# Splitting the weighted output evacuation of the tail tiles between ScalarE and VectorE, with a moved hidden-state transpose

A Trainium2 kernel in raw Bass, reviewed for correctness before it was run.

## The reference

~~~python
import numpy as np
import jax
import jax.numpy as jnp
def _softmax(x, axis=-1):
    return jax.nn.softmax(x, axis=axis)
def _gelu(x):
    return jax.nn.gelu(x, approximate=True)
def _silu(x):
    return jax.nn.silu(x)
def _sigmoid(x):
    return jax.nn.sigmoid(x)
def _layernorm(x, axis=-1, eps=1e-05):
    m = jnp.mean(x, axis=axis, keepdims=True)
    v = jnp.var(x, axis=axis, keepdims=True)
    return (x - m) / jnp.sqrt(v + eps)
def _scatter_add(tgt, idx, src, axis=0):
    return tgt.at[idx].add(src)
def _segment_sum(src, seg, n):
    return jax.ops.segment_sum(src, seg, n)
kernel_name = 'mk_adaln_ffn_d1_seqx_r4_e369a4'
def setup_inputs(seed: int=0):
    np.random.seed(seed)
    _w = jnp.asarray
    def _rec_inputs():
        import jax
        import jax.numpy as jnp
        _rk = jax.random.key(seed)
        x = -0.000125 + 0.9999 * jax.random.normal(jax.random.fold_in(_rk, 1), (4, 512, 512), jnp.float32)
        _lenS = 512 - jax.random.randint(jax.random.fold_in(_rk, 7), (4,), 0, max(1, 512 // 4) + 1, jnp.int32)
        _lenS2 = 512 - jax.random.randint(jax.random.fold_in(_rk, 8), (4,), 0, max(1, 512 // 4) + 1, jnp.int32)
        itok_B_0_3 = jax.random.randint(jax.random.fold_in(_rk, 11), (4,), 0, 4, jnp.int32)
        return (x, itok_B_0_3)
    x, itok_B_0_3 = _rec_inputs()
    def _L0_cond_setup():
        import jax, jax.numpy as jnp
        import numpy as np
        B, S, D_IN, D_OUT, R, E = (8, 512, 512, 512, 16, 4)
        key = jax.random.key(seed)
        ks = jax.random.split(key, 7)
        x = jax.random.normal(ks[0], (B, S, D_IN), dtype=jnp.float32)
        W_base = jax.random.normal(ks[1], (D_OUT, D_IN), dtype=jnp.float32) * 0.02
        Wt = jax.random.normal(ks[2], (D_IN, D_IN), dtype=jnp.float32) * 0.02
        A = jax.random.normal(ks[3], (E, R, D_IN), dtype=jnp.float32) * 0.02
        B_w = jax.random.normal(ks[4], (E, D_OUT, R), dtype=jnp.float32) * 0.02
        Wp = jax.random.normal(ks[5], (D_OUT, D_OUT), dtype=jnp.float32) * 0.02
        scaling = jnp.ones((E,), dtype=jnp.float32)
        adapter_idx = jax.random.randint(ks[6], (B,), 0, E)
        return {'x': x, 'W_base': W_base, 'Wt': Wt, 'A': A, 'B_w': B_w, 'Wp': Wp, 'scaling': scaling, 'adapter_idx': adapter_idx}
    _L0_cond_all = _L0_cond_setup()
    _L0_cond_in = {k: v for k, v in _L0_cond_all.items() if k in ('W_base', 'Wt', 'A', 'B_w', 'Wp', 'scaling')}
    del _L0_cond_all
    def _L0_ffn_setup():
        import jax, jax.numpy as jnp
        import numpy as np
        HIDDEN = 512
        INTER = 352
        NUM_EXPERTS = 16
        TOP_K = 2
        BATCH, SEQ = (2, 512)
        key = jax.random.key(seed)
        ks = jax.random.split(key, 5)
        scale_h = 1.0 / np.sqrt(HIDDEN)
        scale_i = 1.0 / np.sqrt(INTER)
        return {'hidden_states': jax.random.normal(ks[0], (BATCH, SEQ, HIDDEN), jnp.float32), 'gate_w': jax.random.normal(ks[1], (NUM_EXPERTS, HIDDEN), jnp.float32) * scale_h, 'w_gate': jax.random.normal(ks[2], (NUM_EXPERTS, INTER, HIDDEN), jnp.float32) * scale_h, 'w_up': jax.random.normal(ks[3], (NUM_EXPERTS, INTER, HIDDEN), jnp.float32) * scale_h, 'w_down': jax.random.normal(ks[4], (NUM_EXPERTS, HIDDEN, INTER), jnp.float32) * scale_i}
    _L0_ffn_all = _L0_ffn_setup()
    _L0_ffn_in = {k: v for k, v in _L0_ffn_all.items() if k in ('gate_w', 'w_gate', 'w_up', 'w_down')}
    del _L0_ffn_all
    return {'x': x, 'itok_B_0_3': itok_B_0_3, 'L0_cond_W_base': _L0_cond_in['W_base'], 'L0_cond_Wt': _L0_cond_in['Wt'], 'L0_cond_A': _L0_cond_in['A'], 'L0_cond_B_w': _L0_cond_in['B_w'], 'L0_cond_Wp': _L0_cond_in['Wp'], 'L0_cond_scaling': _L0_cond_in['scaling'], 'L0_ffn_gate_w': _L0_ffn_in['gate_w'], 'L0_ffn_w_gate': _L0_ffn_in['w_gate'], 'L0_ffn_w_up': _L0_ffn_in['w_up'], 'L0_ffn_w_down': _L0_ffn_in['w_down']}
def reference(x, itok_B_0_3, L0_cond_W_base, L0_cond_Wt, L0_cond_A, L0_cond_B_w, L0_cond_Wp, L0_cond_scaling, L0_ffn_gate_w, L0_ffn_w_gate, L0_ffn_w_up, L0_ffn_w_down):
    import jax
    import jax.numpy as jnp
    def _L0_cond_ref(x, W_base, Wt, A, B_w, Wp, scaling, adapter_idx):
        import jax, jax.numpy as jnp
        import numpy as np
        B, S, D_IN, D_OUT, R, E = (8, 512, 512, 512, 16, 4)
        base = jnp.einsum('bsi,oi->bso', x, W_base)
        h = jnp.einsum('bsi,ji->bsj', x, Wt)
        Ab = A[adapter_idx]
        Bb = B_w[adapter_idx]
        sc = scaling[adapter_idx]
        z = jnp.einsum('bsj,brj->bsr', h, Ab)
        l = jnp.einsum('bsr,bor->bso', z, Bb)
        lora_out = jnp.einsum('bso,po->bsp', l, Wp) * sc[:, None, None]
        return base + lora_out
    def _L0_ffn_ref(hidden_states, gate_w, w_gate, w_up, w_down):
        import jax, jax.numpy as jnp
        import numpy as np
        HIDDEN = 512
        INTER = 352
        NUM_EXPERTS = 16
        TOP_K = 2
        BATCH, SEQ = (2, 512)
        B, S, H = hidden_states.shape
        E = gate_w.shape[0]
        x = hidden_states.reshape(-1, H)
        T = x.shape[0]
        logits = jnp.dot(x.astype(jnp.float32), gate_w.astype(jnp.float32).T)
        probs = jax.nn.softmax(logits, axis=-1)
        topk_w, topk_idx = jax.lax.top_k(probs, TOP_K)
        topk_w = topk_w / (jnp.sum(topk_w, axis=-1, keepdims=True) + 1e-20)
        combine = jnp.zeros((T, E), dtype=x.dtype).at[jnp.arange(T)[:, None], topk_idx].add(topk_w.astype(x.dtype))
        g = jnp.einsum('th,eih->tei', x, w_gate)
        u = jnp.einsum('th,eih->tei', x, w_up)
        h = jax.nn.silu(g) * u
        expert_out = jnp.einsum('tei,ehi->teh', h, w_down)
        y = jnp.einsum('te,teh->th', combine, expert_out)
        return y.reshape(B, S, H)
    x = x + _L0_ffn_ref(_L0_cond_ref(x, L0_cond_W_base, L0_cond_Wt, L0_cond_A, L0_cond_B_w, L0_cond_Wp, L0_cond_scaling, itok_B_0_3), L0_ffn_gate_w, L0_ffn_w_gate, L0_ffn_w_up, L0_ffn_w_down)
    return x
_drawn_inputs = setup_inputs
def setup_inputs(seed=0):
    import zlib
    import numpy as np
    out = dict(_drawn_inputs(seed))
    spreads = {'L0_cond_scaling': (1.0, 0.6)}
    factors = {'L0_cond_Wt': 4.124, 'L0_cond_A': 4.3, 'L0_cond_B_w': 4.162, 'L0_cond_Wp': 4.211}
    for name, (base, spread) in spreads.items():
        noise = np.random.default_rng([zlib.crc32(name.encode()), seed]).standard_normal(out[name].shape)
        drawn = base * np.exp(spread * noise) if base else spread * noise
        out[name] = jnp.asarray(drawn.astype(out[name].dtype))
    for name, factor in factors.items():
        out[name] = (out[name] * factor).astype(out[name].dtype)
    return out
~~~

## The kernel before

This version passed the check below.

Parts that the change does not touch are left out, as marked.

~~~python
from contextlib import ExitStack, contextmanager, nullcontext
import concourse.bass as bass
from concourse import mybir
P = 128
F32 = mybir.dt.float32
F32R = mybir.dt.float32r
BF16 = mybir.dt.bfloat16
I32 = mybir.dt.int32
U32 = mybir.dt.uint32
ALU = mybir.AluOpType
ACT = mybir.ActivationFunctionType
AX_X = mybir.AxisListType.X
NBATCH, SEQ, H = 4, 512, 512
NADAPT, RANK = 4, 16
NEXP, INTER, TOPK = 16, 352, 2
NTOK = NBATCH * SEQ
KH = H // P
RR = NADAPT * RANK
CH = NTOK // P
CPB = CH // NBATCH
NSEL = CH * TOPK
KI = -(-INTER // P)
ILAST = INTER - (KI - 1) * P
NTILE = (NTOK * TOPK + NEXP * (P - 1)) // P
NFULL = NTOK * TOPK // P
TQ = 48
GU = 2 * INTER
GUW = KH * GU
DW = KI * H
EW = GUW + DW
PARTS = {"gu": (0, GUW), "dn": (GUW, DW)}
G2 = 2 * NEXP
Z2 = 2 * RANK
WG = Z2 + G2
WIDE = WG + 32
ZK = 3 * Z2
TABS = 5
NRAW, NSPLIT = 2, 3
HEAD = KH * RR + KH // 2 * H
WARM = 256
N_WARM0 = 20
C_WORDS, C_LOAD, C_SPLIT = 8, 7, 10
AT_TURN, AT_RANKS, AT_TABLES, AT_NEED, AT_X = (3, 3), (6, 0), (12, 1), (12, 3), (CH - 1, 2)
NYST = 4
NXG, NYS = 8, 4
N_PE, NXS = 7, 4
N_LEAD, N_COPY, N_SOON = 9, 5, 4
T_RETIRE = (NFULL + 3, NFULL + 9)
Q = 32
N_FREE = 3
N_EARLY, C_FLOOR, N_AHEAD = 2, 12, 5
C_SECOND, N_LATE = CH - 1, 3
ROW_GU, ROW_DN = 2816, 2048
W_NEW, W_SLOT = NEXP, 2 * NEXP
SKIP = 4096
C_ID, C_IQ, C_TOK, C_ADP, C_AT, C_BEF, C_TOP, C_RNK, C_SEL, C_SCL, C_GT, C_IDS, CW = (
# ... lines 57 to 59 left out
def build(nc, cst, rcst, head, head2, wt, wpt, wb, wbt, xin, x, wall, out):
    with ExitStack() as ctx:
        def sem(name):
            return ctx.enter_context(nc.semaphore(name))
# ... lines 64 to 77 left out
        SLOT = EW * 4
        o_hi, o_lo, o_raw = 0, NSPLIT * SLOT, 2 * NSPLIT * SLOT
        o_b = o_raw + NRAW * SLOT
        B_SIZE = 36864
        o_c = o_b + B_SIZE
        C_SIZE = arena_size - o_c
# ... lines 84 to 147 left out
        xt_lo = [r_f(f"xt_lo{i}", [P, H], F32R) for i in range(2)]
        ht_hi = [r_e(f"ht_hi{i}", [P, KI * P], F32R) for i in range(2)]
        ht_lo = [r_e(f"ht_lo{i}", [P, KI * P], F32R) for i in range(2)]
        xs = [r_e(f"xs{i}", [P, H], F32) for i in range(NXS - 1)]
        xt = [r_e(f"xt{i}", [P, H], F32) for i in range(2)]
        r_c = region(o_c, C_SIZE)
        late = [r_c(f"xg{i}", [P, H], F32) for i in range(N_EARLY, NXG)]
        ys = [r_c(f"ys{i}", [P, H], F32) for i in range(N_EARLY)]
        xg = [r_c(f"xg{i}", [P, H], F32) for i in range(N_EARLY)] + late
        ys += [r_c(f"ys{i}", [P, H], F32) for i in range(N_EARLY, NYS)]
        r_w = region(o_c, NXG * H * 4)
        w_base_hi, w_base_lo = [r_w(n, [P, KH, H], F32R) for n in ("w_base_hi", "w_base_lo")]
        cs = r_c("cs", [P, CW], F32)
        wtab = r_c("wtab", [P, TQ], F32)
        w12 = r_c("w12", [P, NSEL], F32)
        w_part = [r_c(f"w_part{i}", [P, NSEL], BF16) for i in range(3)]
# ... lines 164 to 170 left out
        T_WORD, T_REX, NTAB = range(3)
        T_TILES, T_RUNS, T_NEED = NEXP, NEXP + 1, NEXP + 2
# ... lines 173 to 178 left out
        bank = [ctx.enter_context(nc.psum_tensor(f"bank{i}", [P, 512], F32)) for i in range(8)]
        qs_bank = [bank[i] for i in (6, 7, 5, 3)]
        g_ps = bank[4][:].rearrange("p (k b n) -> p k b n", k=KH, n=NEXP)
        y_dram = nc.dram_tensor("y_rows", [NTOK, H], F32, kind="Internal").ap()
# ... lines 183 to 191 left out
        m_y = sem("m_y")
        a_p, a_q, a_qt, a_ghi, a_lt, a_exp = [sem("a_" + n) for n in ("p", "q", "qt", "ghi", "lt", "exp")]
        a_xhi, v_xlo = sem("a_xhi"), sem("v_xlo")
        a_whi, v_wlo = sem("a_whi"), sem("v_wlo")
        a_z, v_z, a_qs = sem("a_z"), sem("v_z"), sem("a_qs")
        a_y = sem("a_y")
        v_mask, v_pick, v_qpick, v_qlo, v_q, v_mqg, v_gpad, v_glo = [
            sem("v_" + n) for n in ("mask", "pick", "qpick", "qlo", "q", "mqg", "gpad", "glo")]
        v_sh, v_cho, v_w12, v_ohq, v_ohm, v_tab, v_idx, v_w, v_gidx = [
            sem("v_" + n) for n in ("sh", "cho", "w12", "ohq", "ohm", "tab", "idx", "w", "gidx")]
        v_zero, v_per = sem("v_zero"), sem("v_per")
        d_fill = sem("d_fill")
        v_tok, m_need, v_need = sem("v_tok"), sem("m_need"), sem("v_need")
        p_warm = sem("p_warm")
        v_wd, m_wd = sem("v_wd"), sem("m_wd")
        v_chain = sem("v_chain")
        d_w = {part: sem(f"d_{part}") for part in PARTS}
        d_xs = [sem(f"d_xs{i}") for i in range(NXS)]
        v_xr = sem("v_xr")
        d_g = [sem(f"d_g{i}") for i in range(NXG)]
        d_s = [sem(f"d_s{i}") for i in range(NYS)]
        p_turn = sem("p_turn")
        a_gu, a_dn, v_gu, v_dn = sem("a_gu"), sem("a_dn"), sem("v_gu"), sem("v_dn")
        m_xt, m_ga, m_gu, m_ht, m_dn = [sem("m_" + n) for n in ("xt", "ga", "gu", "ht", "dn")]
        a_xt, v_xt, a_sg, v_h, a_ht, v_ht, a_ys = [
            sem(n) for n in ("a_xt", "v_xt", "a_sg", "v_h", "a_ht", "v_ht", "a_ys")]
        blk = ctx.enter_context(nc.Block())
        @contextmanager
        def in_use(eng, count, t):
            if t < surely.get(eng.engine, NFULL):
                yield
            else:
                with eng.If(count > t):
                    yield
        surely = {}
        def gate_first(t):
            return t == 3 or t >= NFULL
        def go_on(eng, rest, count, t):
            if t >= NFULL:
                rest.enter_context(eng.If(count > t))
                surely[eng.engine] = t + 1
        def table(eng, row, at, least, most):
            cell = at if isinstance(at, bass.DynSlice) else slice(at, at + 1)
            return nc.values_load(tabs[0:1, row, cell], engines=[eng.engine], min_val=least, max_val=most,
                                  skip_runtime_bounds_check_because="made on the chip, from counts that the shapes bound")
        def tile_count(eng):
            eng.wait_ge(v_tab, 1)
            return table(eng, T_REX, T_TILES, NFULL, NTILE)
        def tile_word(eng, t):
            word = table(eng, T_WORD, t, 0, W_SLOT * NSPLIT - 1)
            run = eng.snap(word & (NEXP - 1))
            return run, eng.snap((word // W_NEW) & 1), eng.snap(((run + 1) & 1) * EW), eng.snap((word // W_SLOT) * EW)
        def x_rows(t):
            return bank[0][:] if t < N_PE else xt[t % 2][:]
        def load_part(e, part, ex, at):
            off, n = PARTS[part]
            e.dma_start(w_raw[:, bass.ds(at + off, n)], wall[bass.ds(ex, 1), :, off:off + n].rearrange("a p n -> p (a n)"),
                        max_dma_last_dim=ROW_GU if part == "gu" else ROW_DN).then_inc(d_w[part], 16)
        def split_weights(e, count, t, word, part, own, first=0):
            gu = part == "gu"
            off, n = PARTS[part]
            act = own is a_gu or own is a_dn
            if t == 0:
                if act:
                    e.wait_ge(d_w[part], 16)
                    e.wait_ge(v_xlo, 2 * NBATCH)
                else:
                    e.wait_ge(a_gu if gu else a_dn, 1)
                    e.wait_ge(m_g, 1)
                split_part(e, act, (NRAW - 1) * EW + off + first, off + first, n - first, own)
                return
            run, new, src, dst = word
            fresh = new > 0 if t < surely.get(e.engine, NFULL) else new * W_SLOT * 2 + count > W_SLOT * 2 + t
            with e.If(fresh):
                if act:
                    e.wait_ge(d_w[part], (run + 1) * 16)
                    if t < NSPLIT:
                        e.wait_ge(m_tb, 2)
                    else:
                        e.wait_ge(m_gu if gu else m_dn, t - 2)
                else:
                    e.wait_ge(a_gu if gu else a_dn, run + 1)
                split_part(e, act, src + off, dst + off, n, own)
        def split_part(e, act, src, dst, n, own):
            raw, hi = w_raw[:, bass.ds(src, n)], w_hi[:, bass.ds(dst, n)]
            if act:
                e.activation(hi, raw, ACT.Copy).then_inc(own, 1)
            else:
                e.tensor_tensor(w_lo[:, bass.ds(dst, n)], raw, hi, ALU.subtract).then_inc(own, 1)
        @blk.sync
        def _(e):
# ... lines 283 to 326 left out
            def later_weights(t):
                run, new, at, _ = tile_word(e, t)
                with e.If(new * SKIP + runs - run > SKIP + NRAW):
                    ex = table(e, T_REX, bass.ds(run + NRAW, 1), 0, NEXP - 1)
                    for part in PARTS:
                        e.wait_ge(v_gu if part == "gu" else v_dn, run + 1)
                        e.sem_inc(p_turn, 1)
                        e.wait_ge(d_w[part], (run + NRAW) * 16)
# ... lines 335 to 355 left out
            for i in range(NYS):
                e.wait_ge(d_s[i], lasts[i])
            e.sem_inc(p_turn, 1)
        @blk.tensor
        def _(e):
# ... lines 361 to 496 left out
            def x_turn(e, count, t):
                with in_use(e, count, t):
# ... lines 499 to 501 left out
                    if t >= 1:
                        e.wait_ge(v_xt, t)
                    for k in range(KH):
                        rows = xg[t % NXG][:].rearrange("p (r k) -> p k r", k=KH)[:, k]
# ... lines 506 to 517 left out
            for c in range(3, CH):
# ... lines 519 to 534 left out
                if c == C_WORDS:
                    words_turn()
            def h_turn(t):
                with in_use(e, count, t):
                    if t == 0:
                        e.wait_ge(v_zero, 1)
                    e.wait_ge(v_h, t + 1)
                    if t >= 1:
                        e.wait_ge(v_ht, t)
                    for k in range(KI):
                        w = P if k < KI - 1 else ILAST
                        mm = e.transpose(bank[1][0:w, k * P:(k + 1) * P], hh[t % 2][:, k * P:k * P + w], ident)
                    mm.then_inc(m_ht, 1)
            def gate_up(t):
                with in_use(e, count, t):
                    run, _, _, at = words[t]
                    if t == 0:
                        e.wait_ge(a_y, CH - 1)
                        e.wait_ge(v_idx, 1)
                    if t == 1:
                        e.wait_ge(a_y, CH)
                    e.wait_ge(v_xt, t + 1)
                    e.wait_ge(v_gu, run + 1)
                    if t >= 2:
                        e.wait_ge(v_h, t - 1)
                    for k in range(KH):
                        if t == 0 and k == KH // 2:
                            x_turn(e, count, 1)
                        if t == 2 and k == KH // 2:
                            h_turn(t - 1)
                        hi, lo = (v[t % 2][:, k * P:(k + 1) * P] for v in (xt_hi, xt_lo))
                        trio = ((hi, w_hi), (hi, w_lo), (lo, w_hi))
                        pairs = [(s, i) for i in range(3) for s in range(2)]
                        for s, i in sorted(pairs) if k == KH - 1 and gate_first(t) else pairs:
                            a, w = trio[i]
                            mm = e.matmul(bank[2 + 2 * s + t % 2][:, 0:INTER], a,
                                          w[:, bass.ds(at + (k * GU + s * INTER), INTER)],
                                          start=k == 0 and i == 0, stop=k == KH - 1 and i == 2)
                            if k == KH - 1 and (s, i) == (0, 2) and gate_first(t):
                                mm.then_inc(m_ga, 1)
                    mm.then_inc(m_gu, 1)
            def down(t):
                with in_use(e, count, t):
                    run, _, _, at = words[t]
                    e.wait_ge(v_dn, run + 1)
                    if t == 1:
                        e.wait_ge(v_w, 1)
                    if t >= 2:
                        e.wait_ge(a_ys, t - 1)
                    trio = ((ht_hi, w_hi), (ht_hi, w_lo), (ht_lo, w_hi))
                    order = [(k, i) for k in range(KI) for i in range(3)]
                    if t >= NFULL:
                        e.wait_ge(a_ht, t + 1)
                        order.sort(key=lambda ki: ki[1] == 2)
                    else:
                        e.wait_ge(v_ht, t + 1)
                    for j, (k, i) in enumerate(order):
                        if t >= NFULL and j == 2 * KI:
                            e.wait_ge(v_ht, t + 1)
                        if NFULL <= t + 1 < NTILE and j == 2 * KI:
                            h_turn(t + 1)
                        n = P if k < KI - 1 else ILAST
                        a, w = trio[i]
                        mm = e.matmul(bank[6 + t % 2][:], a[t % 2][0:n, k * P:(k + 1) * P],
                                      w[0:n, bass.ds(at + (GUW + k * H), H)], start=j == 0, stop=j == 3 * KI - 1)
                    mm.then_inc(m_dn, 1)
            gate_up(0)
            e.wait_ge(v_ohq, 1)
            e.wait_ge(v_need, 1)
            slot_tables(bank[7], 2, TABS - 2)
            words[1] = tile_word(e, 1)
            h_turn(0)
            gate_up(1)
            x_turn(e, count, 2)
            words[2] = tile_word(e, 2)
            down(0)
            with ExitStack() as rest:
                for t in range(2, NTILE + 1):
                    go_on(e, rest, count, t - 1)
                    if 3 <= t <= NFULL:
                        h_turn(t - 1)
                    if t + 1 < N_PE:
                        x_turn(e, count, t + 1)
                    if t < NTILE:
                        gate_up(t)
                    if t + 1 < NTILE:
                        words[t + 1] = tile_word(e, t + 1)
                    if t >= 2:
                        down(t - 1)
        @blk.scalar
        def _(e):
            halves = [slice(i * KH // 2, (i + 1) * KH // 2) for i in range(2)]
            e.wait_ge(m_p, 1)
            e.activation(p_sb[:], bank[0][0:RR, :], ACT.Copy).then_inc(a_p, 1)
            e.wait_ge(m_qt, 1)
            e.activation(qt_sb[:], bank[1][0:RR, :], ACT.Copy).then_inc(a_qt, 1)
            e.wait_ge(d_cst, 16)
            e.activation(q_st[:], bank[1][:], ACT.Copy, scale=cs[:, C_SCL:C_SCL + 1]).then_inc(a_q, 1)
            for i, half in enumerate(halves):
                e.wait_ge(d_wbt[i], 16)
                e.activation(w_base_hi[:, half], wbt_sb[:, half], ACT.Copy).then_inc(a_whi, 1)
            def x_split(b):
                for i, half in enumerate(halves):
                    e.wait_ge(d_x[b][i], 16)
                    e.activation(x_hi[:, b, half], x_st[b][:, half], ACT.Copy).then_inc(a_xhi, 1)
            def q_out(b):
                e.wait_ge(m_qs, b + 1)
                e.activation(q_stack[0:ZK, b], qs_bank[b][0:ZK], ACT.Copy).then_inc(a_qs, 1)
            def logits_out(b):
                lg = bank[6 + b % 2]
                e.wait_ge(m_lt, b + 1)
                if b < 2:
                    e.activation(z_stack[0:Z2, b], lg[0:Z2], ACT.Copy).then_inc(a_z, 1)
                e.activation(lt_sb[b * G2:(b + 1) * G2], lg[Z2:WG], ACT.Copy).then_inc(a_lt, 1)
                if b >= 2:
                    e.activation(z_stack[0:Z2, b], lg[0:Z2], ACT.Copy).then_inc(a_z, 1)
                e.wait_ge(a_z, 2 * b + 1)
                e.activation(z_stack[2 * Z2:ZK, b], z_stack[0:Z2, b], ACT.Copy).then_inc(a_z, 1)
            def y_stage(c):
                e.wait_ge(m_y, c + 1)
                if c >= NYST:
                    e.wait_ge(d_y[c % NYST], 16 * (c // NYST))
                e.activation(y_st[c % NYST][:], bank[c % 4][:], ACT.Copy).then_inc(a_y, 1)
            def x_evac(t):
                with in_use(e, count, t):
                    if t < N_PE:
                        e.wait_ge(m_xt, t + 1)
                    else:
                        e.wait_ge(v_xr, t - N_PE + 1)
                    if t >= 2:
                        e.wait_ge(m_gu, t - 1)
                    e.activation(xt_hi[t % 2][:], x_rows(t), ACT.Copy).then_inc(a_xt, 1)
            x_split(0)
            e.wait_ge(m_g, 1)
            e.activation(g_sb[:, :, 0:2 * NBATCH, 0], g_ps, ACT.Copy).then_inc(a_ghi, 1)
            for b in range(NBATCH):
                q_out(b)
# ... lines 672 to 685 left out
            for c in range(4, CH):
                y_stage(c)
                if c == C_SPLIT:
                    count = tile_count(e)
                    split_weights(e, count, 0, None, "gu", a_gu)
                if c == C_SPLIT + 1:
                    split_weights(e, count, 0, None, "dn", a_dn)
                if c == CH - 2:
                    ahead = tile_word(e, 1)
                    x_evac(0)
            def h_evac(t):
                with in_use(e, count, t):
                    e.wait_ge(m_ht, t + 1)
                    if t >= 2:
                        e.wait_ge(m_dn, t - 1)
                    e.activation(ht_hi[t % 2][:], bank[1][:, 0:KI * P], ACT.Copy).then_inc(a_ht, 1)
            def silu(t):
                with in_use(e, count, t):
                    if gate_first(t):
                        e.wait_ge(m_ga, sum(map(gate_first, range(t + 1))))
                    else:
                        e.wait_ge(m_gu, t + 1)
                    for i in range(NYST - 1) if t == 0 else ():
                        e.wait_ge(d_y[i], 16 * (CH // NYST))
                    if t >= 2:
                        e.wait_ge(v_h, t - 1)
                    e.activation(sg[t % 2][:], bank[2 + t % 2][:, 0:INTER], ACT.Silu).then_inc(a_sg, 1)
            def y_weighted(t):
                with in_use(e, count, t):
                    if t == 0:
                        e.wait_ge(v_w, 1)
                    e.wait_ge(m_dn, t + 1)
                    if t >= NYS:
                        e.wait_ge(d_s[t % NYS], 16 * (t // NYS))
                    e.activation(ys[t % NYS][:], bank[6 + t % 2][:], ACT.Copy, scale=wtab[:, t:t + 1]).then_inc(a_ys, 1)
            split_weights(e, count, 1, ahead, "gu", a_gu)
            x_evac(1)
            silu(0)
            split_weights(e, count, 1, ahead, "dn", a_dn)
            h_evac(0)
            word = tile_word(e, 2)
            split_weights(e, count, 2, word, "gu", a_gu)
            ahead = tile_word(e, 3)
            split_weights(e, count, 3, ahead, "gu", a_gu)
            silu(1)
            x_evac(2)
            split_weights(e, count, 2, word, "dn", a_dn)
            y_weighted(0)
            with ExitStack() as rest:
                for t in range(2, NTILE + 1):
                    go_on(e, rest, count, t - 1)
                    word = ahead
                    if t + 2 < NTILE:
                        ahead = tile_word(e, t + 2)
                    if 3 <= t <= NFULL:
                        h_evac(t - 1)
                    if t + 1 < N_PE:
                        x_evac(t + 1)
                    if t == 2:
                        h_evac(t - 1)
                    if 5 <= t < NTILE - 2:
                        split_weights(e, count, t + 2, ahead, "gu", a_gu)
                    if t < NTILE:
                        silu(t)
                    if t < 5:
                        split_weights(e, count, t + 2, ahead, "gu", a_gu)
                    if N_PE <= t + 2 < NTILE:
                        x_evac(t + 2)
                    if t + 1 < NTILE:
                        split_weights(e, count, t + 1, word, "dn", a_dn)
                    if NFULL <= t < NTILE:
                        h_evac(t)
                    if t >= 2:
                        y_weighted(t - 1)
        @blk.vector
        def _(e):
# ... lines 762 to 777 left out
            step(e.tensor_copy(mask[:], cs[:, C_IDS:C_IDS + NBATCH].bitcast(I32)))
            step(e.tensor_scalar(mask[:], mask[:], cs[:, C_ADP:C_ADP + 1], None, ALU.is_equal))
            e.tensor_scalar(scaled[:], mask[:], cs[:, C_SCL:C_SCL + 1], None, ALU.mult).then_inc(v_mask, 1)
            e.tensor_tensor(pick[:, :, 0], mask[0:RR].unsqueeze(2).to_broadcast([RR, NBATCH, RANK]),
                            cs[0:RR, C_RNK:C_RNK + RANK].unsqueeze(1).to_broadcast([RR, NBATCH, RANK]),
                            ALU.mult).then_inc(v_pick, 1)
            for b in range(NBATCH):
                e.tensor_scalar(q_pick[:, b], cs[:, C_SEL:C_SEL + P], mask[:, b:b + 1], None, ALU.mult).then_inc(v_qpick, 1)
            def x_low(b):
                for i, half in enumerate(halves):
# ... lines 788 to 793 left out
            e.wait_ge(a_q, 1)
            e.scalar_tensor_tensor(q_st[RR:P], bank[1][RR:P], cs[RR:P, C_SCL:C_SCL + 1], q_st[RR:P], ALU.mult, ALU.subtract).then_inc(v_qlo, 1)
            e.wait_ge(m_q, 1)
            e.tensor_copy(q_sb[:].rearrange("p k r -> p (k r)"), bank[2][:, 0:KH * RR]).then_inc(v_q, 1)
# ... lines 798 to 801 left out
            e.tensor_tensor(pick[:, :, 1], bank[3][0:RR, 0:NEXP].unsqueeze(1).to_broadcast([RR, NBATCH, NEXP]),
                            scaled[0:RR].unsqueeze(2).to_broadcast([RR, NBATCH, NEXP]), ALU.mult).then_inc(v_mqg, 1)
            e.wait_ge(a_whi, 2)
            e.tensor_tensor(w_base_lo[:, halves[1]], wbt_sb[:, halves[1]], w_base_hi[:, halves[1]], ALU.subtract).then_inc(v_wlo, 1)
# ... lines 806 to 843 left out
            e.tensor_tensor_scan(so_far[:].rearrange("p n c -> p (n c)"), go_back[:].rearrange("p n c -> p (n c)"),
                                 chosen[:].rearrange("p n c -> p (n c)"), 0.0, ALU.mult, ALU.add).then_inc(v_per, 1)
            z_low(3)
            def softmax_sums():
# ... lines 848 to 854 left out
            def token_weights():
# ... lines 856 to 859 left out
                step(e.reciprocal(w_one[:], w_sum[:]))
                e.tensor_tensor(w12[:, 0:CH], w1[:], w_one[:], ALU.mult).then_inc(v_chain, 1)
                done[0] += 1
                step(e.tensor_tensor(w12[:, CH:NSEL], w2[:], w_one[:], ALU.mult))
# ... lines 864 to 883 left out
            step(e.tensor_scalar(has, ntile, 0.0, None, ALU.is_gt))
            e.scalar_tensor_tensor(g2[:, 0], end, at, has, ALU.is_le, ALU.mult).then_inc(v_chain, 1)
            e.scalar_tensor_tensor(g2[:, 1], end, prev, has, ALU.is_le, ALU.mult).then_inc(v_chain, 1)
            done[0] += 2
            step(e.tensor_tensor(t1[:], has.unsqueeze(1).to_broadcast([P, NEXP, NEXP]), cum, ALU.mult))
# ... lines 889 to 899 left out
            step(e.scalar_tensor_tensor(new, new, float(W_NEW), run, ALU.mult, ALU.add))
            e.tensor_scalar(words_f[:, 1:2], of16, float(NEXP - 1), None, ALU.min).then_inc(v_chain, 1)
            done[0] += 1
            step(e.scalar_tensor_tensor(words_f[:, 0:1], slot3, float(W_SLOT), new, ALU.mult, ALU.add))
# ... lines 904 to 927 left out
            def weigh(i):
                e.tensor_tensor(oh_q[:, :, 2 + i], where, wide(w_part[i][:]), ALU.mult).then_inc(v_chain, 1)
                done[0] += 1
            where = oh_q[:, :, 4]
            iqs = cs[:, C_IQ:C_IQ + TQ].unsqueeze(1).to_broadcast([P, NSEL, TQ])
            e.wait_ge(m_y, 2 * CPB)
            step(e.tensor_tensor(where, wide(tile_f[:]), iqs, ALU.is_equal))
            e.tensor_scalar(oh_q[:, :, 1], where, cs[:, C_AT:C_AT + 1], None, ALU.mult).then_inc(v_chain, 1)
            done[0] += 1
            for k in range(TOPK):
                ks = slice(k * CH, (k + 1) * CH)
                e.tensor_tensor(oh_q[:, ks, 0], where[:, ks], cs[:, C_TOK:C_TOK + CH].unsqueeze(2).to_broadcast([P, CH, TQ]),
                                ALU.mult).then_inc(v_chain, 1)
                done[0] += 1
            e.wait_ge(v_chain, done[0])
# ... lines 943 to 948 left out
            e.tensor_tensor(toks[:], tok_a[:, 0:N_EARLY], bank[4][:, TQ:TQ + N_EARLY], ALU.add).then_inc(v_tok, 1)
            step(e.tensor_scalar(emp_f[:], bank[4][:, 0:TQ], 1.0, float(SKIP), ALU.is_lt, ALU.mult))
            step(e.tensor_tensor(emp_f[:], emp_f[:], tok_a[:], ALU.add))
            e.tensor_tensor(sidx[:], emp_f[:], bank[4][:, TQ:2 * TQ], ALU.add).then_inc(v_idx, 1)
            e.wait_ge(m_need, 1)
            step(e.tensor_reduce(need[:], bank[7][0:1, 0:N_EARLY * P].rearrange("p (i n) -> p i n", n=P), AX_X, ALU.max))
            e.tensor_scalar(tabs[:, T_REX, T_NEED:T_NEED + N_EARLY], need[:], float(C_FLOOR * P - 1), None, ALU.max).then_inc(v_need, 1)
            token_weights()
            e.wait_ge(v_w12, 1)
# ... lines 958 to 966 left out
            e.wait_ge(v_chain, done[0])
            split_weights(e, count, 0, None, "gu", v_gu, half)
            e.wait_ge(a_y, CH - 1)
            e.memset(bank[1][ILAST:P, (KI - 1) * P:KI * P], 0.0).then_inc(v_zero, 1)
            count = tile_count(e)
            def y_low(t):
                with in_use(e, count, t):
                    e.wait_ge(a_xt, t + 1)
                    e.tensor_tensor(xt_lo[t % 2][:], x_rows(t), xt_hi[t % 2][:], ALU.subtract).then_inc(v_xt, 1)
            def x_turned(t):
                n = t - N_PE
                with in_use(e, count, t):
                    e.wait_ge(d_xs[n % NXS], (n // NXS + 1) * 16 * (P // Q))
                    if n >= 2:
                        e.wait_ge(v_xt, t - 1)
                    e.transpose(xt[t % 2][:].rearrange("p (k i g) -> p g k i", k=KH, g=P // Q),
                                xs[n % NXS][:].rearrange("p (g j k) -> p g k j", g=P // Q, k=KH)).then_inc(v_xr, 1)
            def h_low(t):
                with in_use(e, count, t):
                    e.wait_ge(a_ht, t + 1)
                    e.tensor_tensor(ht_lo[t % 2][:], bank[1][:, 0:KI * P], ht_hi[t % 2][:], ALU.subtract).then_inc(v_ht, 1)
            def product(t):
                with in_use(e, count, t):
                    e.wait_ge(a_sg, t + 1)
                    if gate_first(t):
                        e.wait_ge(m_gu, t + 1)
                    if t >= 2:
                        e.wait_ge(m_ht, t - 1)
                    e.tensor_tensor(hh[t % 2][:], sg[t % 2][:], bank[4 + t % 2][:, 0:INTER], ALU.mult).then_inc(v_h, 1)
            y_low(0)
            weigh(1)
            e.wait_ge(v_chain, done[0])
            e.tensor_tensor(where, where, wide(w_part[2][:]), ALU.mult).then_inc(v_ohq, 1)
            split_weights(e, count, 0, None, "dn", v_dn)
            word = tile_word(e, 1)
            split_weights(e, count, 1, word, "gu", v_gu)
            y_low(1)
            product(0)
            e.wait_ge(m_tb, 2)
            step(e.tensor_copy(wtab[:], bank[7][:, 2 * TQ:3 * TQ]))
            step(e.tensor_tensor(wtab[:], wtab[:], bank[7][:, TQ:2 * TQ], ALU.add))
            e.tensor_tensor(wtab[:], wtab[:], bank[7][:, 0:TQ], ALU.add).then_inc(v_w, 1)
            h_low(0)
            split_weights(e, count, 1, word, "dn", v_dn)
            word = tile_word(e, 2)
            split_weights(e, count, 2, word, "gu", v_gu)
            product(1)
            y_low(2)
            split_weights(e, count, 2, word, "dn", v_dn)
            ahead = tile_word(e, 3)
            with ExitStack() as rest:
                for t in range(2, NTILE + 1):
                    go_on(e, rest, count, t - 1)
                    here, word = word, ahead
                    if t == 2:
                        split_weights(e, count, t + 1, word, "gu", v_gu)
                    if t <= NFULL:
                        h_low(t - 1)
                    if t + 1 < N_PE:
                        y_low(t + 1)
                    if N_PE <= t < NTILE:
                        split_weights(e, count, t, here, "dn", v_dn)
                    if 3 <= t < NTILE - 1:
                        split_weights(e, count, t + 1, word, "gu", v_gu)
                    if t < NTILE:
                        product(t)
                    if t + 2 < NTILE:
                        ahead = tile_word(e, t + 2)
                    if t + 1 < N_PE:
                        split_weights(e, count, t + 1, word, "dn", v_dn)
                    if N_PE <= t + 2 < NTILE:
                        y_low(t + 2)
                    if N_PE <= t + 3 < NTILE:
                        x_turned(t + 3)
                    if NFULL <= t < NTILE:
                        h_low(t)
        @blk.gpsimd
        def _(e):
            e.memset(warm[:], 0.0).then_inc(p_warm, 1)
            count = tile_count(e)
            e.wait_ge(v_gidx, 1)
            def gather(t):
                with in_use(e, count, t):
                    old = t - NXG
                    if 0 <= old < N_PE:
                        e.wait_ge(m_xt, old + 1)
                    if old >= N_PE:
                        e.wait_ge(d_xs[(old - N_PE) % NXS], ((old - N_PE) // NXS + 1) * 16 * (P // Q))
                    e.indirect_dma_start(out=xg[t % NXG][:], out_offset=None, in_=y_dram,
                                         in_offset=bass.IndirectOffsetOnAxis(ap=gidx[:, t:t + 1], axis=0)
                                         ).then_inc(d_g[t % NXG], 16)
            def ahead(t):
                return min(2 * t + N_AHEAD, t + N_LEAD, NTILE - 1) if t >= 0 else N_AHEAD - 1
            def scatter(t):
                with in_use(e, count, t):
                    late = range(max(t - N_FREE + 1, 0), t)
                    done = {u: 16 * (u // NYS + 1) for u in late}
                    if t >= NYS + N_FREE:
                        first = table(e, T_WORD, t, 0, W_SLOT * NSPLIT - 1) & W_NEW
                        done = {u: e.snap(first + 16 * (u // NYS)) for u in late}
                    for u in late:
                        e.wait_ge(d_s[u % NYS], done[u])
                    e.sem_inc(p_turn, 1)
                    if t >= N_FREE:
                        e.wait_ge(d_s[(t - N_FREE) % NYS], 16 * ((t - N_FREE) // NYS + 1))
                    e.wait_ge(a_ys, t + 1)
                    e.indirect_dma_start(out=out, out_offset=bass.IndirectOffsetOnAxis(ap=sidx[:, t:t + 1], axis=0),
                                         in_=ys[t % NYS][:], in_offset=None, bounds_check=NTOK - 1,
                                         oob_is_err=False, compute_op=ALU.add).then_inc(d_s[t % NYS], 16)
            e.wait_ge(v_need, 1)
            for t in range(N_EARLY):
                top = table(e, T_REX, T_NEED + t, C_FLOOR * P - 1, NTOK - 1) & (NTOK - 1)
                stores = [e.snap((top + P * (NYST - i)) // SEQ * 16) for i in range(NYST)]
                for i in range(NYST):
                    e.wait_ge(d_y[i], stores[i])
                e.sem_inc(p_turn, 1)
                gather(t)
            for i in range(NYST):
                e.wait_ge(d_y[i], 16 * (CH // NYST))
            gather(2)
            e.wait_ge(m_ht, 1)
            gather(3)
            e.wait_ge(m_xt, 3)
            gather(4)
            e.wait_ge(v_idx, 1)
            for b in range(NBATCH):
                e.wait_ge(d_out[b], 16)
            with ExitStack() as rest:
                for t in range(NTILE):
                    go_on(e, rest, count, t)
                    for u in range(ahead(t - 1) + 1, ahead(t) + 1):
# ... lines 1098 to 1101 left out
def kernel(**inputs):
# ... lines 1103 to 1116 left out
    low, rank = np.arange(P) // RR, np.arange(P) % RANK
    cst[:, C_RNK:C_RNK + RANK] = rank[:, None] == np.arange(RANK)
    cst[:, C_SEL:C_SEL + ZK] = (rank[:, None] == np.arange(ZK) % RANK) & (low[:, None] == np.arange(ZK) // (2 * Z2))
    rcst = np.zeros((P, RW), np.float32)
    rcst[:, R_TRI:R_TRI + P] = np.triu(np.ones((P, P)), 1) - 1
# ... lines 1122 to 1131 left out
    gt = chunks(get["L0_ffn_gate_w"].T)
    cst[:, C_IDS:C_IDS + NBATCH] = get["itok_B_0_3"][None, :].view(np.float32)
    cst[:, C_SCL] = np.tile(np.repeat(get["L0_cond_scaling"], RANK), P // RR)
    cst[:, C_GT:C_GT + KH * NEXP] = gt.reshape(P, -1)
# ... lines 1136 to 1151 left out
    aps = {k: nc.dram_tensor(k, v.shape, mybir.dt.from_np(v.dtype), kind="ExternalInput").ap() for k, v in arrays.items()}
    out = nc.dram_tensor("out", (NTOK, H), F32, kind="ExternalOutput").ap()
# ... lines 1154 to 1157 left out
~~~

## The change

For the tiles from `NFULL` on, which exist only when expert runs leave partial tiles, the down-projection result is scaled and copied out of PSUM by two engines. ScalarE takes the left 256 columns in `y_weighted` and VectorE takes the right 256 in the new `y_right`, which shortens the tail. A new semaphore `v_ys` tells TensorE when the bank is free and GpSimd when the row tile is complete. The transpose of tile `NFULL` moves from the middle of `down(NFULL - 1)` to just after it, so that the unconditional tile's matmuls are not broken by a branch.

~~~diff
--- before.py
+++ after.py
@@ -212,10 +212,10 @@
         d_s = [sem(f"d_s{i}") for i in range(NYS)]
         p_turn = sem("p_turn")
         a_gu, a_dn, v_gu, v_dn = sem("a_gu"), sem("a_dn"), sem("v_gu"), sem("v_dn")
         m_xt, m_ga, m_gu, m_ht, m_dn = [sem("m_" + n) for n in ("xt", "ga", "gu", "ht", "dn")]
-        a_xt, v_xt, a_sg, v_h, a_ht, v_ht, a_ys = [
-            sem(n) for n in ("a_xt", "v_xt", "a_sg", "v_h", "a_ht", "v_ht", "a_ys")]
+        a_xt, v_xt, a_sg, v_h, a_ht, v_ht, a_ys, v_ys = [
+            sem(n) for n in ("a_xt", "v_xt", "a_sg", "v_h", "a_ht", "v_ht", "a_ys", "v_ys")]
         blk = ctx.enter_context(nc.Block())
         @contextmanager
         def in_use(eng, count, t):
             if t < surely.get(eng.engine, NFULL):
@@ -580,8 +580,10 @@
                     if t == 1:
                         e.wait_ge(v_w, 1)
                     if t >= 2:
                         e.wait_ge(a_ys, t - 1)
+                    if t >= NFULL + 2:
+                        e.wait_ge(v_ys, t - 1 - NFULL)
                     trio = ((ht_hi, w_hi), (ht_hi, w_lo), (ht_lo, w_hi))
                     order = [(k, i) for k in range(KI) for i in range(3)]
                     if t >= NFULL:
                         e.wait_ge(a_ht, t + 1)
@@ -590,15 +592,17 @@
                         e.wait_ge(v_ht, t + 1)
                     for j, (k, i) in enumerate(order):
                         if t >= NFULL and j == 2 * KI:
                             e.wait_ge(v_ht, t + 1)
-                        if NFULL <= t + 1 < NTILE and j == 2 * KI:
+                        if NFULL < t + 1 < NTILE and j == 2 * KI:
                             h_turn(t + 1)
                         n = P if k < KI - 1 else ILAST
                         a, w = trio[i]
                         mm = e.matmul(bank[6 + t % 2][:], a[t % 2][0:n, k * P:(k + 1) * P],
                                       w[0:n, bass.ds(at + (GUW + k * H), H)], start=j == 0, stop=j == 3 * KI - 1)
                     mm.then_inc(m_dn, 1)
+                if t + 1 == NFULL:
+                    h_turn(t + 1)
             gate_up(0)
             e.wait_ge(v_ohq, 1)
             e.wait_ge(v_need, 1)
             slot_tables(bank[7], 2, TABS - 2)
@@ -716,9 +720,10 @@
                         e.wait_ge(v_w, 1)
                     e.wait_ge(m_dn, t + 1)
                     if t >= NYS:
                         e.wait_ge(d_s[t % NYS], 16 * (t // NYS))
-                    e.activation(ys[t % NYS][:], bank[6 + t % 2][:], ACT.Copy, scale=wtab[:, t:t + 1]).then_inc(a_ys, 1)
+                    n = H if t < NFULL else H // 2
+                    e.activation(ys[t % NYS][:, 0:n], bank[6 + t % 2][:, 0:n], ACT.Copy, scale=wtab[:, t:t + 1]).then_inc(a_ys, 1)
             split_weights(e, count, 1, ahead, "gu", a_gu)
             x_evac(1)
             silu(0)
             split_weights(e, count, 1, ahead, "dn", a_dn)
@@ -992,8 +997,13 @@
                         e.wait_ge(m_gu, t + 1)
                     if t >= 2:
                         e.wait_ge(m_ht, t - 1)
                     e.tensor_tensor(hh[t % 2][:], sg[t % 2][:], bank[4 + t % 2][:, 0:INTER], ALU.mult).then_inc(v_h, 1)
+            def y_right(t):
+                with in_use(e, count, t):
+                    e.wait_ge(m_dn, t + 1)
+                    e.wait_ge(d_s[t % NYS], 16 * (t // NYS))
+                    e.tensor_scalar(ys[t % NYS][:, H // 2:H], bank[6 + t % 2][:, H // 2:H], wtab[:, t:t + 1], None, ALU.mult).then_inc(v_ys, 1)
             y_low(0)
             weigh(1)
             e.wait_ge(v_chain, done[0])
             e.tensor_tensor(where, where, wide(w_part[2][:]), ALU.mult).then_inc(v_ohq, 1)
@@ -1039,8 +1049,10 @@
                     if N_PE <= t + 3 < NTILE:
                         x_turned(t + 3)
                     if NFULL <= t < NTILE:
                         h_low(t)
+                    if t > NFULL:
+                        y_right(t - 1)
         @blk.gpsimd
         def _(e):
             e.memset(warm[:], 0.0).then_inc(p_warm, 1)
             count = tile_count(e)
@@ -1069,8 +1081,10 @@
                     e.sem_inc(p_turn, 1)
                     if t >= N_FREE:
                         e.wait_ge(d_s[(t - N_FREE) % NYS], 16 * ((t - N_FREE) // NYS + 1))
                     e.wait_ge(a_ys, t + 1)
+                    if t >= NFULL:
+                        e.wait_ge(v_ys, t + 1 - NFULL)
                     e.indirect_dma_start(out=out, out_offset=bass.IndirectOffsetOnAxis(ap=sidx[:, t:t + 1], axis=0),
                                          in_=ys[t % NYS][:], in_offset=None, bounds_check=NTOK - 1,
                                          oob_is_err=False, compute_op=ALU.add).then_inc(d_s[t % NYS], 16)
             e.wait_ge(v_need, 1)
~~~

## The check

The check is the build for the chip, then a run in the instruction-level simulator with its race detector on. The run must end, and the outputs must be finite and agree with the reference within bounds. The ways it can end:

A. it passes
B. a data race: two accesses to the same memory (SBUF, PSUM or DRAM) that nothing orders, a PSUM bank conflict among them
C. a semaphore race: a wait that different increments can meet, or an increment or clear that is not ordered with a wait and can change what the wait sees
D. deadlock or hang: instructions wait on each other for ever, whether the build finds the cycle, the simulator stops, or the run times out
E. NaN or inf turns up in an output or on the way
F. wrong values: finite, but they differ from the reference by more than the check allows
G. a read of memory that was never written or still holds another tile's data, or an access out of bounds
H. the build refuses the kernel: no space, an operand or instruction that the hardware rules do not allow, or a check of the builder such as low-precision accumulation
I. the chip stops the program with an error

## The review, before the run

The numbers are `NFULL` = 4096/128 = 32, `NTILE` = 6128//128 = 47 and `NYS` = 4. The new path covers tiles 32 to 46.

**Counts of `v_ys`.** `y_right(t - 1)` runs for loop trips 33 to 47, so tile t brings `v_ys` to t - 31. The scatter waits for `t + 1 - NFULL`, the same number. `down(34)` waits for 1, which is `y_right(32)`, the last VectorE reader of bank 6. `down(33)` needs only `a_ys` >= 32, because `y_weighted(31)` still copies the whole bank. Safe.

**Conditionals.** At trip t, `go_on(..., t - 1)` sets `surely` to t. `y_right(t - 1)` and `y_weighted(t - 1)` therefore run under the same test, `count > t - 1`, and the scatter uses the matching test. Safe.

**Reuse of `ys`.** `y_right(32)` waits for `d_s[0]` >= 128, and scatters 0, 4, ..., 28 are eight increments of 16. Scatter 32 cannot add to that semaphore until `v_ys` >= 1, so no later increment can meet the wait. The two engines write disjoint columns, and the scatter waits for both. Safe.

**`wtab` on VectorE.** VectorE wrote it with `.then_inc(v_w, 1)` and does not wait for `v_w` itself. `down(1)` waits for `v_w`, and `y_right` waits for a later `m_dn`, so the order holds through TensorE. Safe.

**Deadlock.** `y_right(t - 1)` needs `down(t - 1)`. That contains `h_turn(t)`, which needs `product(t)` and `h_low(t - 1)`. Both stand earlier in VectorE's stream, as do the weight splits and `y_right(t - 3)`. Scatter t - 5 depends on earlier trips only.

The moved `h_turn(32)` still precedes `h_evac(32)` and `h_low(32)`. Its needs, `v_h` >= 33 and `v_ht` >= 32, are met before either engine blocks on it. No cycle found.

**Shapes and numerics.** `tensor_scalar` with a [P, 1] fp32 scalar and `None` has the form used elsewhere in the kernel. It has one PSUM input and an fp32 SBUF output. The product is the same fp32 scaling, and the halves 0:256 and 256:512 cover the row.

**PSUM bank sharing, the place to trust least.** `y_weighted(t)` reads `bank[6 + t % 2][:, 0:n]` on ScalarE. `y_right(t)` reads `bank[6 + t % 2][:, H // 2:H]` on VectorE. A bank holds 512 fp32 columns, so both halves lie in one bank, on all 128 partitions.

Both instructions are released by `e.wait_ge(m_dn, t + 1)`, plus the same `d_s` wait. VectorE does not wait for `a_ys`, and ScalarE does not wait for `v_ys`. Nothing orders the two reads.

The Trainium skill's PSUM page says that two engines on the same bank and 32-partition quadrant collide even when both only read, and even at disjoint columns.

The overlap is likely in time too. For the last real tile, t = count - 1, the next tile's `h_evac` and `h_low` are skipped, so both engines can be sitting on the same `m_dn` increment. On earlier tail tiles `h_low` delays VectorE somewhat but gives no ordering against `y_weighted`.

The old code shows no such pair. `h_low` follows `a_ht`, `y_low` follows `a_xt`, and `silu` and `product` use different banks. In the old version only ScalarE evacuated banks 6 and 7 in this phase. Ordering `y_right` after `a_ys`, or putting the halves in different banks, would remove the conflict.

The remaining doubt is whether the race detector counts two unordered reads of one bank as a conflict. If it looks only for pairs with a write, every other order holds and the version passes.

Chances: A 0.35, B 0.56, C 0.02, D 0.02, E 0.005, F 0.015, G 0.01, H 0.01, I 0.01.

Forecast: B

## The result

The version failed with a data race.

~~~text
PsumBankConflict: PSUM bank conflict (core 0): DVE READ(bank6) and the earlier Activation READ(bank6) both use PSUM bank 6, partitions 0-31, and nothing orders them: the earlier instruction is Activation instruction #214 and engine DVE is only synchronized with Activation instructions through #213. Two engines may not access one 2048-byte PSUM bank within the same 32-partition quadrant at the same time, reads included and whether or not their bytes overlap (here partitions 0-127 on Activation and 0-127 on DVE): the bank is one single-ported RAM per partition and the hardware does not arbitrate. On trn2 the NEFF runs to completion and NRT reports TRAINIUM_NC_ERROR_TYPE_PSUM_COLLISION (NRT_EXEC_COMPLETED_WITH_ERR, code 1004), a colliding read can return corrupted data and a colliding Activation or DVE write is mostly dropped; measured for every pairing of a PE write, an Activation read or write and a DVE read or write in one block, clean across quadrants and across banks. Order the two with a semaphore wait, or put them on different banks. (neuron-cc's scheduler fences such pairs, in a pass concourse does not run; Tile serializes the accesses to each PSUM bank.)
Prior Instruction I-14185 : ACT Activation wait:S[d_s0]>=128 out=[dt.float32@ys0_142_set:[[512, 128], [1, 256]]] in=[dt.float32@bank6_set:[[512, 128], [1, 256]], 0, dt.float32@wtab_151_set+32:[[48, 128], [1, 1]], 0] func=ActivationFunctionType.Copy  update:S[a_ys]++1
Current Instruction I-18301 : DVE TensorScalarPtr wait:S[d_s0]>=128 out=[dt.float32@ys0_142_set+256:[[512, 128], [1, 256]]] in=[dt.float32@bank6_set+256:[[512, 128], [1, 256]], dt.float32@wtab_151_set+32:[[48, 128], [1, 1]]] op0=AluOpType.mult reverse0=False op1=AluOpType.bypass reverse1=False apply_transpose=False is_tensor_scalar_addr=False is_scalar_tensor_tensor=False is_tensor_tensor_scan=False negate_second_output=False  update:S[v_ys]++1
~~~

## The repair

A later version passed the same check. Against the failing version:

~~~diff
--- before.py
+++ after.py
@@ -207,20 +207,20 @@
         v_chain = sem("v_chain")
         d_w = {part: sem(f"d_{part}") for part in PARTS}
         d_xs = [sem(f"d_xs{i}") for i in range(NXS)]
         v_xr = sem("v_xr")
         d_g = [sem(f"d_g{i}") for i in range(NXG)]
         d_s = [sem(f"d_s{i}") for i in range(NYS)]
         p_turn = sem("p_turn")
         a_gu, a_dn, v_gu, v_dn = sem("a_gu"), sem("a_dn"), sem("v_gu"), sem("v_dn")
         m_xt, m_ga, m_gu, m_ht, m_dn = [sem("m_" + n) for n in ("xt", "ga", "gu", "ht", "dn")]
-        a_xt, v_xt, a_sg, v_h, a_ht, v_ht, a_ys, v_ys = [
-            sem(n) for n in ("a_xt", "v_xt", "a_sg", "v_h", "a_ht", "v_ht", "a_ys", "v_ys")]
+        a_xt, v_xt, a_sg, v_h, a_ht, v_ht, a_ys = [
+            sem(n) for n in ("a_xt", "v_xt", "a_sg", "v_h", "a_ht", "v_ht", "a_ys")]
         blk = ctx.enter_context(nc.Block())
         @contextmanager
         def in_use(eng, count, t):
             if t < surely.get(eng.engine, NFULL):
                 yield
             else:
                 with eng.If(count > t):
                     yield
         surely = {}
@@ -575,20 +575,18 @@
                     mm.then_inc(m_gu, 1)
             def down(t):
                 with in_use(e, count, t):
                     run, _, _, at = words[t]
                     e.wait_ge(v_dn, run + 1)
                     if t == 1:
                         e.wait_ge(v_w, 1)
                     if t >= 2:
                         e.wait_ge(a_ys, t - 1)
-                    if t >= NFULL + 2:
-                        e.wait_ge(v_ys, t - 1 - NFULL)
                     trio = ((ht_hi, w_hi), (ht_hi, w_lo), (ht_lo, w_hi))
                     order = [(k, i) for k in range(KI) for i in range(3)]
                     if t >= NFULL:
                         e.wait_ge(a_ht, t + 1)
                         order.sort(key=lambda ki: ki[1] == 2)
                     else:
                         e.wait_ge(v_ht, t + 1)
                     for j, (k, i) in enumerate(order):
                         if t >= NFULL and j == 2 * KI:
@@ -715,20 +713,19 @@
                         e.wait_ge(v_h, t - 1)
                     e.activation(sg[t % 2][:], bank[2 + t % 2][:, 0:INTER], ACT.Silu).then_inc(a_sg, 1)
             def y_weighted(t):
                 with in_use(e, count, t):
                     if t == 0:
                         e.wait_ge(v_w, 1)
                     e.wait_ge(m_dn, t + 1)
                     if t >= NYS:
                         e.wait_ge(d_s[t % NYS], 16 * (t // NYS))
-                    n = H if t < NFULL else H // 2
-                    e.activation(ys[t % NYS][:, 0:n], bank[6 + t % 2][:, 0:n], ACT.Copy, scale=wtab[:, t:t + 1]).then_inc(a_ys, 1)
+                    e.activation(ys[t % NYS][:], bank[6 + t % 2][:], ACT.Copy, scale=wtab[:, t:t + 1]).then_inc(a_ys, 1)
             split_weights(e, count, 1, ahead, "gu", a_gu)
             x_evac(1)
             silu(0)
             split_weights(e, count, 1, ahead, "dn", a_dn)
             h_evac(0)
             word = tile_word(e, 2)
             split_weights(e, count, 2, word, "gu", a_gu)
             ahead = tile_word(e, 3)
             split_weights(e, count, 3, ahead, "gu", a_gu)
@@ -992,23 +989,18 @@
                     e.tensor_tensor(ht_lo[t % 2][:], bank[1][:, 0:KI * P], ht_hi[t % 2][:], ALU.subtract).then_inc(v_ht, 1)
             def product(t):
                 with in_use(e, count, t):
                     e.wait_ge(a_sg, t + 1)
                     if gate_first(t):
                         e.wait_ge(m_gu, t + 1)
                     if t >= 2:
                         e.wait_ge(m_ht, t - 1)
                     e.tensor_tensor(hh[t % 2][:], sg[t % 2][:], bank[4 + t % 2][:, 0:INTER], ALU.mult).then_inc(v_h, 1)
-            def y_right(t):
-                with in_use(e, count, t):
-                    e.wait_ge(m_dn, t + 1)
-                    e.wait_ge(d_s[t % NYS], 16 * (t // NYS))
-                    e.tensor_scalar(ys[t % NYS][:, H // 2:H], bank[6 + t % 2][:, H // 2:H], wtab[:, t:t + 1], None, ALU.mult).then_inc(v_ys, 1)
             y_low(0)
             weigh(1)
             e.wait_ge(v_chain, done[0])
             e.tensor_tensor(where, where, wide(w_part[2][:]), ALU.mult).then_inc(v_ohq, 1)
             split_weights(e, count, 0, None, "dn", v_dn)
             word = tile_word(e, 1)
             split_weights(e, count, 1, word, "gu", v_gu)
             y_low(1)
             product(0)
@@ -1044,20 +1036,18 @@
                         ahead = tile_word(e, t + 2)
                     if t + 1 < N_PE:
                         split_weights(e, count, t + 1, word, "dn", v_dn)
                     if N_PE <= t + 2 < NTILE:
                         y_low(t + 2)
                     if N_PE <= t + 3 < NTILE:
                         x_turned(t + 3)
                     if NFULL <= t < NTILE:
                         h_low(t)
-                    if t > NFULL:
-                        y_right(t - 1)
         @blk.gpsimd
         def _(e):
             e.memset(warm[:], 0.0).then_inc(p_warm, 1)
             count = tile_count(e)
             e.wait_ge(v_gidx, 1)
             def gather(t):
                 with in_use(e, count, t):
                     old = t - NXG
                     if 0 <= old < N_PE:
@@ -1076,20 +1066,18 @@
                     if t >= NYS + N_FREE:
                         first = table(e, T_WORD, t, 0, W_SLOT * NSPLIT - 1) & W_NEW
                         done = {u: e.snap(first + 16 * (u // NYS)) for u in late}
                     for u in late:
                         e.wait_ge(d_s[u % NYS], done[u])
                     e.sem_inc(p_turn, 1)
                     if t >= N_FREE:
                         e.wait_ge(d_s[(t - N_FREE) % NYS], 16 * ((t - N_FREE) // NYS + 1))
                     e.wait_ge(a_ys, t + 1)
-                    if t >= NFULL:
-                        e.wait_ge(v_ys, t + 1 - NFULL)
                     e.indirect_dma_start(out=out, out_offset=bass.IndirectOffsetOnAxis(ap=sidx[:, t:t + 1], axis=0),
                                          in_=ys[t % NYS][:], in_offset=None, bounds_check=NTOK - 1,
                                          oob_is_err=False, compute_op=ALU.add).then_inc(d_s[t % NYS], 16)
             e.wait_ge(v_need, 1)
             for t in range(N_EARLY):
                 top = table(e, T_REX, T_NEED + t, C_FLOOR * P - 1, NTOK - 1) & (NTOK - 1)
                 stores = [e.snap((top + P * (NYST - i)) // SEQ * 16) for i in range(NYST)]
                 for i in range(NYST):
                     e.wait_ge(d_y[i], stores[i])
~~~

## Which parts matter

Each of these was run through the same check:

- only the part of the repair at lines 584 to 585 (from `if t >= NFULL + 2:`) of the failing version: failed with a data race, as before
- only the part of the repair at lines 724 to 725 (from `n = H if t < NFULL else H // 2`) of the failing version: failed with a data race, as before
- only the part of the repair at lines 1053 to 1054 (from `if t > NFULL:`) of the failing version: deadlocked ("DeadlockException: Deadlock detected! / simulate(): machine quiescent with 6 timeline(s) still parked — deadlock: /   core 0 I-14381: parked on SemWait { wait: SyncWait { sync_type: semaphore, id: 207, ant_name: Some("m_ht"), wait_mode: sem_ge_imm, wait_value: Some(36), wait_reg: None }, receive_overhead_ns: 4 }")
- only the part of the repair at lines 1085 to 1086 (from `if t >= NFULL:`) of the failing version: failed with a data race, as before
- the repair without its part at lines 216 to 217 (from `a_xt, v_xt, a_sg, v_h, a_ht, v_ht, a_ys, v_ys = [`) of the failing version: passed the check
- the repair without its part at lines 724 to 725 (from `n = H if t < NFULL else H // 2`) of the failing version: gave wrong values ("output 0 (4, 512, 512): relative error 4.294e-01 (under 2e-2 is asked for); farthest at (1, 411, 489): 101.14848327636719 for -6.576650142669678")

## Why

The fault is one unordered pair of PSUM reads. `y_weighted(t)` on ScalarE reads `bank[6 + t % 2][:, 0:n]`, with `n = H // 2` from tile `NFULL` on. `y_right(t)` on VectorE reads `bank[6 + t % 2][:, H // 2:H]`. A bank holds 512 fp32 columns, so both halves lie in the same bank, on all 128 partitions.

The message names tile 32. Both instructions take their scale from `wtab` at offset +32, write slot `ys0`, read `bank6` and wait for `d_s0` >= 128, which is `16 * (32 // 4)`.

Both also wait for `m_dn` >= 33. That orders each reader after TensorE but not against the other. `y_right` has no wait for `a_ys`, and `y_weighted` has none for `v_ys`.

"Only synchronized ... through #213" agrees with the code. In trip 33 ScalarE runs `h_evac(33)` and then `y_weighted(32)`. VectorE runs `h_low(33)`, which waits for `a_ht` >= 34 and so for `h_evac(33)`, and then `y_right(32)`. VectorE thus knows ScalarE up to the instruction just before `y_weighted(32)`. The tool does not name #213, so this is a reading of the code.

The repair takes the split out and leaves ScalarE as the only reader of the bank in this phase. This cures the fault rather than silencing the check, at the price of the intended sharing.

- Lines 1053 to 1054, the call of `y_right`, carry the second read. Removed alone, they turn the race into a deadlock, because nothing raises `v_ys` any more. In trip 35 of TensorE, `down(34)` stops at `e.wait_ge(v_ys, t - 1 - NFULL)`, which stands before its matmuls and before the `h_turn(35)` among them. In trip 35 of ScalarE, `h_evac(35)` waits for `m_ht` >= 36, the printed value, which that `h_turn(35)` would give. So ScalarE waits for TensorE, and TensorE waits for an increment that no longer exists.
- Lines 584 to 585 and 1085 to 1086, the waits for `v_ys`, must therefore go with the call. Removing either pair alone left the race.
- Lines 724 to 725 give ScalarE the whole row again. Restoring them alone left the race. The repair without them gave wrong values, farthest at column 489, in the right half. With `y_right` gone, nothing writes `ys` columns 256 to 511 for these tiles, so the scatter would add what an earlier tile left in the slot.
- Lines 216 to 217 only drop the name `v_ys`. The repair passes without them. The definition of `y_right` is dead once its call is gone (not run alone).

The repair keeps the moved `h_turn` and passes, so that part of the change has nothing to do with the failure.

Adding `e.wait_ge(a_ys, t + 1)` to `y_right` would order the pair and keep two engines, but they would run one after the other (not run).

Not settled: whether later tail tiles would also be reported, though they run the same code, and which pairs the partial runs reported.

## On a chip

Yes, it can do harm: the Trainium skill's PSUM page reports that ScalarE and VectorE reads overlapping in one bank and quadrant raise `PSUM_COLLISION` (status 1004), mostly with wrong data, even at disjoint columns. Harm needs the two reads to overlap in time, and no run above shows how often they would; `h_low(33)` before `y_right(32)` on VectorE may set them apart.

## The review in hindsight

The forecast was right. The deciding step was to treat the two column halves as one bank: "both halves lie in one bank, on all 128 partitions", followed by the check that "VectorE does not wait for `a_ys`, and ScalarE does not wait for `v_ys`". Its comparison with the old code, where only ScalarE evacuated banks 6 and 7 in this phase, also matches what the repair restores.

The report did not turn on the timing argument. That looked first to "the last real tile, t = count - 1", and the reported pair belongs to tile 32, one of the earlier tail tiles for which the review also found no ordering. The partial run that stopped on `m_ht` >= 36, at `h_evac(35)` by code order, shows that tile 32 was not the last. The finding did not depend on this, because the missing order holds for every tail tile.

The 0.35 left on a pass was high. It rested on doubt whether the race detector counts two unordered reads, although the review itself cited that reads alone collide on the chip.

The review's account of `v_ys` counts, `ys` reuse and the moved `h_turn` was not contradicted by any run.

## What to carry to other kernels

When one engine's PSUM evacuation is split between ScalarE and VectorE, compare the bank and the 32-partition quadrant, not the columns: disjoint columns of one bank in one quadrant still conflict, and two reads are enough. A shared wait on the producer orders each reader after the producer and leaves the readers unordered with each other, so look for a wait from one reader to the other or for separate banks. When such a split is taken back, remove the second reader, every wait on its semaphore and the narrowed range of the first reader together; parts of that here gave a race, a deadlock or wrong values.
